# A change to a kernel

A Trainium2 kernel in raw Bass for eight cores. Each change is traced through the code before it is run; then its result is given, and at the end why.

## The inputs

The reference program's inputs, by name, type and shape, before any split over the cores:

~~~text
L0_attn_x: float32 [4, 4096, 1024]
L0_attn_Wd: float32 [1024, 1024]
L0_attn_bd: float32 [1024]
L0_attn_Wi: float32 [1024, 1024]
L0_attn_bi: float32 [1024]
L0_attn_gamma: float32 [1024]
L0_attn_beta: float32 [1024]
L0_ffn_router_w: float32 [1024, 8]
L0_ffn_w1: float32 [8, 1024, 4096]
L0_ffn_b1: float32 [8, 4096]
L0_ffn_w2: float32 [8, 4096, 1024]
L0_ffn_b2: float32 [8, 1024]
L0_ffn_gamma: float32 [8, 1024]
L0_ffn_beta: float32 [8, 1024]
~~~

## The kernel

This version passes the check below. Parts that the changes do not touch are left out, as marked.

~~~python
import numpy as np
from contextlib import ExitStack
import concourse.bass as bass
import concourse.mybir as mybir
from concourse.bass import IndirectOffsetOnAxis
from concourse.bass_utils import run_bass_kernel_spmd
F32 = mybir.dt.float32
BF16 = mybir.dt.bfloat16
I32 = mybir.dt.int32
U32 = mybir.dt.uint32
AF = mybir.ActivationFunctionType
ALU = mybir.AluOpType
AX = mybir.AxisListType
D = 1024
FC = 8
FF = 4096
E = 8
T_ALL = 4096
T_OWN = 2048
ST = 512
NT = T_ALL // ST
OWN0 = NT // 2
NU = T_ALL // 128
NV = T_OWN // 128
U0 = NU - NV
BLK = 256
NB = (2 * T_OWN + E * (BLK - 1)) // BLK
NCH = 16
CH = 2048
NCA = 12
# ... lines 31 to 42 left out
def constants():
# ... lines 44 to 51 left out
    c[:, C_TOK:C_P] = p + 128 * np.arange(NV)
    c[:, C_P:] = p
    return c
def build_nc():
    nc = bass.Bass("TRN2", target_bir_lowering=False)
    def din(name, shape):
        return nc.dram_tensor(name, shape, F32, kind="ExternalInput").ap()
# ... lines 59 to 64 left out
    abet = din("abet", [1, D])
    rw = din("rw", [128, FC * E])
    w1t = din("w1t", [E * NCH * 128, CH])
    w2t = din("w2t", [E * NCH * 128, CH])
# ... lines 69 to 72 left out
    ids = nc.dram_tensor("ids_scr", [E * T_OWN, 2], F32, kind="Internal").ap()
# ... lines 74 to 77 left out
    def sem(name):
        return stack.enter_context(nc.semaphore(name))
    def sems(name, n):
        return [sem(f"{name}{i}") for i in range(n)]
    def sb(name, shape, dt, scope=stack):
        return scope.enter_context(nc.sbuf_tensor(name, shape, dt))
    idb, cst, gbl, lrw = sem("idb"), sem("cst"), sem("gbl"), sem("lrw")
    wdi, w1p, w1q, w2p = sems("wdi", FC), sem("w1p"), sem("w1q"), sems("w2p", 4)
    xl, xp_ld, xo, xns = sems("xl", XB), sems("xp_ld", 4), sems("xo", 4), sems("xns", 3)
    idz, dmp, scat = sem("idz"), sem("dmp"), sem("scat")
    idl, xgl, b1l, rowl, yadd = sems("idl", 3), sems("xgl", 3), sems("b1l", 2), sem("rowl"), sem("yadd")
    w1l, w2l = sems("w1l", NCH), sems("w2l", NCH)
    xtt, dimm, stt_, rtt, rtr, rnk, cntm = (
        sem("xtt"), sem("dimm"), sem("stt_"), sem("rtt"), sem("rtr"), sem("rnk"), sem("cntm"))
    tT, w1m, w2m, w2h = sem("tT"), sem("w1m"), sem("w2m"), sem("w2h")
    xnd, xte, diev, xxd, xn2, rte, gsg, gel = (
# ... lines 94 to 104 stand in the diff
    ones_b = sb("ones_b", [128, 128], BF16)
    cstf = sb("cstf", [128, C_N], F32)
    sel_c = sb("sel_c", [128, 1], F32)
    bd_c = sb("bd_c", [128, FC], F32)
    bi_c = sb("bi_c", [128, FC], F32)
    rw_b = sb("rw_b", [128, FC * E], BF16)
    cum = sb("cum", [128, E], BF16)
    cnt = sb("cnt", [128, E], F32)
# ... lines 113 to 116 left out
    rs1 = sb("rs1", [128, NU], F32)
    nm1 = sb("nm1", [128, NU], F32)
    rp1 = sb("rp1", [128, NV], F32)
    st2c = sb("st2c", [128, 2 * NV], F32)
    bst = sb("bst", [128, 12], F32)
    mv_s = [sb(f"mv_s{i}", [128, 2], F32) for i in range(2)]
    mv_m = [sb(f"mv_m{i}", [128, 2], F32) for i in range(2)]
    rss = [sb(f"rss{i}", [128, 1], F32) for i in range(2)]
# ... lines 125 to 128 left out
    lg = sb("lg", [128, E], F32)
    mx = sb("mx", [128, E], F32)
    ix = sb("ix", [128, E], U32)
    ixf = sb("ixf", [128, 2 * NV], F32)
    dgap = sb("dgap", [128, NV], F32)
    m12 = [sb(f"m12_{i}", [128, 2 * E], F32) for i in range(2)]
    mb = [sb(f"mb{i}", [128, E], BF16) for i in range(2)]
    rsel = sb("rsel", [128, 2 * E], F32)
    rsum = sb("rsum", [128, 2], F32)
    slot = sb("slot", [128, 2 * NV], I32)
    tg = sb("tg", [128, NV * 4], F32)
# ... lines 140 to 167 left out
    w1a = sb("w1a", [128, NCA * CH], BF16)
    pall = stack.enter_context(nc.psum_tensor("pall", [128, 4096], F32))
    def bank(i, n=1):
        return pall[:, i * 512:(i + n) * 512]
    ssm = ExitStack()
    wdi_b = sb("wdi_b", [128, 2 * FC * D], BF16, ssm)
# ... lines 174 to 176 left out
    dec = [sb(f"dec_{i}", [128, ST], F32, ssm) for i in range(2)]
    inj = [sb(f"inj_{i}", [128, ST], F32, ssm) for i in range(2)]
    states = [sb(f"states_{i}", [128, FC * ST], F32, ssm) for i in range(2)]
    xp = [sb(f"xp_{i}", [128, D], F32, ssm) for i in range(4)]
    xr = [sb(f"xr_{i}", [128, D], BF16, ssm) for i in range(3)]
    xn2T = [sb(f"xn2T_{i}", [128, D], BF16, ssm) for i in range(2)]
    gam_r = sb("gam_r", [128, D], F32, ssm)
    bet_r = sb("bet_r", [128, D], F32, ssm)
    ssm.close()
    ffn = ExitStack()
    w1b = sb("w1b", [128, (NCH - NCA) * CH], BF16, ffn)
    w2sb = sb("w2sb", [128, NCH * CH], BF16, ffn)
    hT = [sb(f"hT_{i}", [128, 32 * BLK], BF16, ffn) for i in range(2)]
    xrow = [[sb(f"xrow_{i}_{h}", [128, D], BF16, ffn) for h in range(2)] for i in range(3)]
    xT = sb("xT", [128, FC * BLK], BF16, ffn)
# ... lines 192 to 197 stand in the diff
        return idsb[:, (2 * j + h) * 2:(2 * j + h) * 2 + 2]
    with nc.Block() as block:
        @block.sync
        def _(y):
# ... lines 202 to 205 left out
            def load_xp(v):
                if v >= 4:
                    y.wait_ge(xo[v % 4], 16 * (v // 4))
                    y.wait_ge(xn2, v - 3)
                u = U0 + v
                y.dma_start(xp[v % 4][:], ssm_x[u * 128:(u + 1) * 128, :]).then_inc(xp_ld[v % 4], 16)
            def store_mid(v):
                y.wait_ge(ymid, v + 1)
                y.dma_start(out[v * 128:(v + 1) * 128, :], xp[v % 4][:]).then_inc(xo[v % 4], 16)
            def store_xn2(v):
                y.wait_ge(xn2, v + 1)
                y.dma_start(xn2d[v * 128:(v + 1) * 128, :], xr[v % 3][:]).then_inc(xns[v % 3], 16)
# ... lines 218 to 239 stand in the diff
            def then(ins):
                ins.then_inc(p_seq, 1)
                chain[0] += 1
                q.wait_ge(p_seq, chain[0])
            def root(of_mv, eps):
                then(q.tensor_scalar(p_h[:], of_mv[:, 1:2], eps, 0.5, ALU.add, ALU.mult))
                then(q.tensor_scalar(p_y[:].bitcast(I32), p_h[:].bitcast(I32), -0.5, SEED,
                                     ALU.mult, ALU.add))
                for i in range(3):
                    if i:
                        then(q.tensor_scalar(p_y[:], p_t[:], 1.5, p_y[:], ALU.subtract, ALU.mult))
                    then(q.tensor_scalar(p_t[:], p_y[:], p_h[:], p_y[:], ALU.mult, ALU.mult))
            def root_of_states(v):
                q.wait_ge(mvs, v + 1)
                root(mv_s[v % 2], EPS1)
                q.tensor_scalar(rss[v % 2][:], p_t[:], 1.5, p_y[:], ALU.subtract, ALU.mult
                                ).then_inc(rsd, 1)
                q.wait_ge(rsd, v + 1)
            def norm_of_xmid(v):
                to = st2c[:, 2 * v:2 * v + 2]
                q.wait_ge(mvm, v + 1)
                root(mv_m[v % 2], EPS1)
                then(q.tensor_scalar(to[:, 0:1], p_t[:], 1.5, p_y[:], ALU.subtract, ALU.mult))
                q.tensor_scalar(to[:, 1:2], mv_m[v % 2][:, 0:1], -1.0, to[:, 0:1],
# ... lines 264 to 277 stand in the diff
                    q.indirect_dma_start(
                        ids, IndirectOffsetOnAxis(slot[:, 2 * v + c:2 * v + c + 1], 0),
# ... lines 280 to 286 stand in the diff
            q.dma_start(lower_b[:], lower_dram).then_inc(lrw, 16)
# ... lines 288 to 315 stand in the diff
                    q.indirect_dma_start(id_of(j, h), None, ids,
                                         IndirectOffsetOnAxis(idxx[:, 2 * j + h:2 * j + h + 1], 0),
                                         bounds_check=slot_rows, oob_is_err=False).then_inc(idl[j % 3], 16)
            def tokens_of(j):
                q.wait_ge(idl[j % 3], 32 * (j // 3 + 1))
                q.tensor_copy(idxt[:, 2 * j:2 * j + 2],
                              idsb[:, 4 * j:4 * j + 4].rearrange("p (h w) -> p h w", h=2)[:, :, 1]
                              ).then_inc(idc, 1)
                q.wait_ge(idc, j + 1)
# ... lines 325 to 341 left out
            def add_out(j, halves):
                for h in halves:
                    at = 2 * j + h
                    then(q.tensor_scalar(idxo[:, at:at + 1], id_of(j, h)[:, 1:2], fil[:, at:at + 1],
                                         dump[:, at:at + 1], ALU.mult, ALU.add))
                for h in halves:
# ... lines 348 to 350 left out
                    q.indirect_dma_start(out, IndirectOffsetOnAxis(idxo[:, 2 * j + h:2 * j + h + 1], 0),
                                         tb[h][:], None, bounds_check=out_rows,
                                         compute_op=ALU.add).then_inc(yadd, 16)
            def gather_w(dst, table, signal, j, c):
                at = j * NCH + c
                q.indirect_dma_start(dst, None, table, IndirectOffsetOnAxis(idxw[:, at:at + 1], 0),
                                     bounds_check=w_rows, oob_is_err=False).then_inc(signal, 16)
            q.wait_ge(scat, 32 * NV)
            q.wait_ge(tbx, 1)
            gather_ids(0)
            gather_ids(1)
            for i in range(4):
                q.wait_ge(xo[i], 16 * (NV // 4))
            for i in range(3):
                q.wait_ge(xns[i], 16 * ((NV - i + 2) // 3))
            q.wait_ge(dmp, 32)
# ... lines 367 to 372 stand in the diff
                    gather_ids(i + 2)
                if i + 1 < NB:
                    tokens_of(i + 1)
# ... lines 376 to 386 left out
                if 1 <= i < NB:
                    for c in range(NCH):
                        q.wait_ge(w2m, NCH * (i - 1) + c + 1)
                        gather_w(w2sb[:, c * CH:(c + 1) * CH], w2t, w2l[c], i, c)
            q.wait_ge(yadd, 32 * NB)
        @block.tensor
        def _(t):
            def transpose_x(u):
# ... lines 395 to 400 stand in the diff
                                      xn[u % 2][:, kk * 128:(kk + 1) * 128], ident_b[:])
                ins.then_inc(xtt, 1)
            def products(k, m):
                if k == 0:
# ... lines 405 to 458 stand in the diff
                        t.wait_ge(xte, 4 * (k + 1))
                    products(k, 2 * s)
                if step == 20:
# ... lines 462 to 481 stand in the diff
                if j > 0:
                    t.wait_ge(xTe, j)
                to = bank(6, 2).bitcast(BF16)
                for kk in range(FC):
                    for h in range(2):
                        at = kk * BLK + h * 128
                        ins = t.transpose(to[:, at:at + 128],
                                          xrow[j % 3][h][:, kk * 128:(kk + 1) * 128], ident_b[:])
                ins.then_inc(tT, 1)
            def up(j):
                t.wait_ge(xTe, j + 1)
                for m in range(32):
# ... lines 494 to 504 left out
                    for kk in range(FC):
                        at = ((m % 2) * FC + kk) * 128
                        ins = t.matmul(pall[:, (m % 2) * 512:(m % 2) * 512 + BLK], w[:, at:at + 128],
                                       xT[:, kk * BLK:(kk + 1) * BLK],
                                       start=(kk == 0), stop=(kk == FC - 1))
                    ins.then_inc(w1m, 1)
            def down_half(j, kk, h):
                for dh in range(2):
                    at = kk * D + dh * 512
                    ins = t.matmul(bank(2 + 2 * h + dh),
                                   hT[j % 2][:, kk * BLK + h * 128:kk * BLK + (h + 1) * 128],
                                   w2sb[:, at:at + 512], start=(kk == 0), stop=(kk == 31))
                return ins
            def w2_there(j, c):
                if j > 0:
                    t.wait_ge(w2l[c], 16 * j)
                else:
                    t.wait_ge(w2p[c // 4], 16)
            def down(j):
# ... lines 524 to 526 left out
                for c in range(NCH):
                    w2_there(j, c)
                    for kk in (2 * c, 2 * c + 1):
                        for h in range(2):
                            ins = down_half(j, kk, h)
                    ins.then_inc(w2m, 1)
                    if c == 10 and j + 2 < NB:
                        transpose_block(j + 2)
            def last_down(j):
                t.wait_ge(gel, 32 * (j + 1))
                t.wait_ge(psv, 2 * j)
                for h in range(2):
                    for kk in range(32):
                        if h == 0 and kk % 2 == 0:
                            w2_there(j, kk // 2)
                        ins = down_half(j, kk, h)
                    ins.then_inc(w2h, 1)
# ... lines 544 to 551 left out
        def _(s):
            s.dma_start(bd_c[:], bd).then_inc(cst, 16)
            s.dma_start(bi_c[:], bi).then_inc(cst, 16)
# ... lines 555 to 557 left out
            s.dma_start(gam_r[:], agam[0].partition_broadcast(128)).then_inc(gbl, 16)
            s.dma_start(bet_r[:], abet[0].partition_broadcast(128)).then_inc(gbl, 16)
            def norm_x(u):
                s.wait_ge(sts, u // 4 + 1)
                if u >= 2:
                    s.wait_ge(xtt, u - 1)
                s.activation(xn[u % 2][:], x1[u % XB][:], AF.Identity, bias=nm1[:, u:u + 1],
                             scale=rs1[:, u:u + 1]).then_inc(xnd, 1)
            def keep_xT(u):
                k, sub = u // 4, u % 4
                s.wait_ge(xtt, u + 1)
                if k >= 2:
                    s.wait_ge(dimm, 16 * (k - 1))
                s.activation(
# ... lines 572 to 586 stand in the diff
                s.wait_ge(xp_ld[v % 4], 16 * (v // 4 + 1))
                s.activation(xp[v % 4][:], xp[v % 4][:], AF.Identity, bias=nm1[:, u:u + 1],
                             scale=rp1[:, v:v + 1]).then_inc(xxd, 1)
            def norm_xmid(v):
                s.wait_ge(st2, v + 1)
                if v >= 3:
                    s.wait_ge(xns[v % 3], 16 * (v // 3))
                    s.wait_ge(rtt, v - 2)
                s.activation(xr[v % 3][:], xp[v % 4][:], AF.Identity,
                             bias=st2c[:, 2 * v + 1:2 * v + 2], scale=st2c[:, 2 * v:2 * v + 1]
                             ).then_inc(xn2, 1)
            def keep_xn2T(v):
# ... lines 599 to 635 stand in the diff
                if i >= 2:
                    s.wait_ge(w2m, NCH * (i - 1))
                for m in range(32):
                    s.wait_ge(w1m, 32 * i + m + 1)
                    s.activation(hT[i % 2][:, m * BLK:(m + 1) * BLK],
                                 pall[:, (m % 2) * 512:(m % 2) * 512 + BLK], AF.Gelu,
                                 bias=b1c[i % 2][:, m:m + 1]).then_inc(gel, 1)
        @block.vector
        def _(v_):
            done = [None]
            count = {}
            def ends(ins, of=v_seq):
                count[of] = count.get(of, 0) + 1
                ins.then_inc(of, 1)
                done[0] = (of, count[of])
            def after():
                v_.wait_ge(*done[0])
            def moments(src, of_bst, to, signal=v_seq):
                after()
                ends(v_.bn_stats(of_bst[:, 0:6], src[:, 0:512]))
                ends(v_.bn_stats(of_bst[:, 6:12], src[:, 512:1024]))
                after()
                ends(v_.bn_aggr(to, of_bst[:]), signal)
            def moments_of_x(u):
                s = u % 4
                v_.wait_ge(xl[u % XB], 16 * (u // XB + 1))
                moments(x1[u % XB], bst, mv_x[:, 2 * s:2 * s + 2])
            def norms_of_x(g):
                m_ = mv_x[:].rearrange("p (s w) -> p s w", w=2)
                rs, nm = rs1[:, 4 * g:4 * g + 4], nm1[:, 4 * g:4 * g + 4]
                after()
                ends(v_.tensor_scalar(n_h[:], m_[:, :, 1], EPS1, 0.5, ALU.add, ALU.mult))
                after()
                ends(v_.tensor_scalar(n_y[:].bitcast(I32), n_h[:].bitcast(I32), -0.5, SEED,
                                      ALU.mult, ALU.add))
                for i in range(3):
                    after()
                    ends(v_.tensor_tensor(n_t[:], n_y[:], n_y[:], ALU.mult))
                    after()
                    ends(v_.tensor_tensor(n_t[:], n_t[:], n_h[:], ALU.mult))
                    after()
                    ends(v_.scalar_tensor_tensor(n_y[:] if i < 2 else rs, n_t[:], 1.5, n_y[:],
                                                 ALU.subtract, ALU.mult))
                after()
                if 4 * g >= U0:
                    ends(v_.tensor_scalar(rp1[:, 4 * g - U0:4 * g - U0 + 4], rs, 1.0, None, ALU.add))
                ends(v_.scalar_tensor_tensor(nm, m_[:, :, 0], -1.0, rs, ALU.mult, ALU.mult), sts)
            def scan(k, m):
                n = 8 * k + m
                if k == OWN0 and m == 0:
                    v_.wait_ge(cst, 80)
                    after()
                    ends(v_.tensor_scalar(carry[:], states[(k - 1) % 2][:, ST - 1::ST], sel_c[:, 0:1],
                                          None, ALU.mult))
# ... lines 690 to 692 left out
                v_.wait_ge(diev, 2 * n + 2)
# ... lines 694 to 697 left out
                else:
                    first = states[(k - 1) % 2][:, m * ST + ST - 1:m * ST + ST]
                ends(v_.tensor_tensor_scan(states[k % 2][:, m * ST:(m + 1) * ST], dec[n % 2][:],
# ... lines 701 to 716 stand in the diff
                moments(x, bst, mv_m[v % 2][:], mvm)
            def choose(v):
# ... lines 719 to 725 stand in the diff
                ends(v_.max_index(ix[:], mx[:], lg[:]))
                after()
                ends(v_.tensor_copy(two, ix[:, 0:2]))
                ends(v_.tensor_tensor(dgap[:, v:v + 1], mx[:, 0:1], mx[:, 1:2], ALU.subtract), dv)
                after()
                ends(v_.tensor_tensor(m_, cstf[:, C_IOTA:C_IOTA + E].unsqueeze(1).to_broadcast([128, 2, E]),
                                      two.unsqueeze(2).to_broadcast([128, 2, E]), ALU.is_equal))
                after()
                ends(v_.tensor_tensor(mb[v % 2][:], m_[:, 0], m_[:, 1], ALU.add), mvv)
            def place(v):
# ... lines 736 to 744 stand in the diff
                after()
                ends(v_.scalar_tensor_tensor(slot[:, 2 * v:2 * v + 2], ixf[:, 2 * v:2 * v + 2],
                                             float(T_OWN), rsum[:], ALU.mult, ALU.add), slv)
            v_.memset(ones_b[:], 1.0)
            v_.memset(ones8[:], 1.0)
            ends(v_.memset(cum[:], 0.0), v_init)
            for u in range(4):
                moments_of_x(u)
            norms_of_x(0)
# ... lines 754 to 785 stand in the diff
                return a.rearrange("p (j e) -> p j e", e=E)
            scr = hT[1][:].bitcast(F32)
            le, oh, tj = (scr[:, i * NB * E:(i + 1) * NB * E] for i in range(3))
# ... lines 789 to 795 stand in the diff
                                  cstf[:, C_THR:C_JJ].rearrange("p (e i) -> p e i", e=E), ALU.is_gt))
            after()
            ends(v_.tensor_reduce(nbe[:], cmpe.rearrange("p (e i) -> p e i", e=E), AX.X, ALU.add))
            after()
            ends(v_.tensor_scalar(nbe[:], nbe[:], 1.0, None, ALU.add))
            after()
            ends(v_.tensor_tensor_scan(inc_[:], ones8[:], nbe[:], 0.0, ALU.mult, ALU.add))
# ... lines 803 to 808 left out
            ends(v_.tensor_reduce(ej[:], grid(le), AX.X, ALU.add))
            ends(v_.tensor_tensor(grid(tj), grid(le), by_block(nbe[:]), ALU.mult))
# ... lines 811 to 813 left out
            ends(v_.tensor_reduce(exj[:], grid(tj), AX.X, ALU.add))
            after()
            ends(v_.tensor_tensor(grid(tj), grid(oh), by_block(cnt[:]), ALU.mult))
            ends(v_.scalar_tensor_tensor(r0[:], exj[:], -float(BLK), cstf[:, C_JV:C_HP], ALU.mult, ALU.add))
            after()
            ends(v_.tensor_reduce(nj[:], grid(tj), AX.X, ALU.add))
            ends(v_.scalar_tensor_tensor(row0[:], ej[:], float(T_OWN), r0[:], ALU.mult, ALU.add))
            after()
            ends(v_.tensor_tensor(rem[:], nj[:], r0[:], ALU.subtract))
            hp = cstf[:, C_HP:C_WC].unsqueeze(1).to_broadcast([128, NB, 2])
            def halves(a):
                return a[:].rearrange("p (j h) -> p j h", h=2)
            def per_half(a):
                return a[:].unsqueeze(2).to_broadcast([128, NB, 2])
            ends(v_.tensor_tensor(halves(idxf), per_half(row0), hp, ALU.add))
            after()
            ends(v_.tensor_tensor(halves(inv), hp, per_half(rem), ALU.is_ge))
            ends(v_.tensor_scalar(idxb1[:], ej[:], 128.0, cstf[:, C_P:C_N], ALU.mult, ALU.add))
            after()
            ends(v_.scalar_tensor_tensor(idxx[:], inv[:], float(BIG), idxf[:], ALU.mult, ALU.add), tbx)
# ... lines 834 to 836 left out
            ends(v_.tensor_scalar(chg[:, 1:NB], chg[:, 1:NB], -float(BIG), float(BIG), ALU.mult, ALU.add))
# ... lines 838 to 844 left out
            ends(v_.tensor_tensor(
                idxw[:].rearrange("p (j c) -> p j c", c=NCH)[:, 1:NB],
                wbase[:, 1:NB].unsqueeze(2).to_broadcast([128, NB - 1, NCH]),
                cstf[:, C_WC:C_TOK].unsqueeze(1).to_broadcast([128, NB - 1, NCH]), ALU.add), tbw)
            def keep_block(j):
# ... lines 850 to 852 left out
                ends(v_.tensor_copy(xT[:], bank(6, 2).bitcast(BF16)), xTe)
            def residual(j, h):
                after()
                ends(v_.tensor_tensor(tb[h][:], bank(2 + 2 * h, 2), rowc[:, 0:D], ALU.add))
                after()
                ends(v_.tensor_tensor(tb[h][:], tb[h][:], xrow[j % 3][h][:], ALU.add), psv)
            def normalise(j, h):
                y = rs2[:]
                moments(tb[h], bst2, mv2[:])
                after()
                ends(v_.tensor_scalar(v_h[:], mv2[:, 1:2], EPS2, 0.5, ALU.add, ALU.mult))
                ends(v_.scalar_tensor_tensor(tb[h][:], tb[h][:], mv2[:, 0:1], rowc[:, D:2 * D],
                                             ALU.subtract, ALU.mult))
                after()
                ends(v_.tensor_scalar(y.bitcast(I32), v_h[:].bitcast(I32), -0.5, SEED, ALU.mult, ALU.add))
                for _ in range(3):
                    after()
                    ends(v_.scalar_tensor_tensor(v_t[:], y, v_h[:], y, ALU.mult, ALU.mult))
                    after()
                    ends(v_.scalar_tensor_tensor(y, v_t[:], 1.5, y, ALU.subtract, ALU.mult))
                after()
                ends(v_.scalar_tensor_tensor(tb[h][:], tb[h][:], y, rowc[:, 2 * D:3 * D], ALU.mult, ALU.add))
                after()
                ends(v_.tensor_scalar(tb[h][:], tb[h][:], id_of(j, h)[:, 0:1], None, ALU.mult), yv)
            def finish(j):
                v_.wait_ge(w2m, NCH * (j + 1))
                v_.wait_ge(rowl, 16 * (j + 1))
                if j > 0:
                    v_.wait_ge(yadd, 32 * j)
                for h in range(2):
                    residual(j, h)
                for h in range(2):
                    normalise(j, h)
# ... lines 886 to 894 stand in the diff
                v_.wait_ge(w2h, h + 1)
                residual(NB - 1, h)
# ... lines 897 to 903 left out
def kernel(L0_attn_x, L0_attn_Wd, L0_attn_bd, L0_attn_Wi, L0_attn_bi,
# ... lines 905 to 915 left out
    common = {
# ... lines 917 to 920 left out
        "abet": np.ascontiguousarray(f32(L0_attn_beta).reshape(1, D)),
        "rw": np.ascontiguousarray(
            f32(L0_ffn_router_w).reshape(FC, 128, E).transpose(1, 0, 2)).reshape(128, FC * E),
        "w1t": np.ascontiguousarray(w1).reshape(E * NCH * 128, CH),
        "w2t": np.ascontiguousarray(w2).reshape(E * NCH * 128, CH),
# ... lines 926 to 945 left out
~~~

## The check

Each version is built for the chip and then run in the instruction-level simulator with its race detector on. The run must end, and the outputs must be finite and agree with the reference within bounds. A version can fail by a data race, a semaphore race, a deadlock, NaN or inf, wrong values, a read of memory that it has not written, or a refusal by the build. The simulator fills memory that was never written with NaN and refuses most reads of bytes that still belong to an earlier tile.

## Change 1, to the kernel above

~~~diff
--- before.py
+++ after.py
@@ -94,11 +94,11 @@
         sem("xnd"), sem("xte"), sem("diev"), sem("xxd"), sem("xn2"), sem("rte"), sem("gsg"), sem("gel"))
     v_seq, v_init, sts, scn, mvs, ymid, mvm = (
         sem("v_seq"), sem("v_init"), sem("sts"), sem("scn"), sem("mvs"), sem("ymid"), sem("mvm"))
-    lgv, dv, mvv, slv, cumv, tbx, tbw = (
-        sem("lgv"), sem("dv"), sem("mvv"), sem("slv"), sem("cumv"), sem("tbx"), sem("tbw"))
+    lgv, dv, mvv, slv, tbx, tbw = (
+        sem("lgv"), sem("dv"), sem("mvv"), sem("slv"), sem("tbx"), sem("tbw"))
     xTe, psv, yv = sem("xTe"), sem("psv"), sem("yv")
-    bta, zer, p_seq, rsd, st2, idc = (
-        sem("bta"), sem("zer"), sem("p_seq"), sem("rsd"), sem("st2"), sem("idc"))
+    bta = sems("bta", 2)
+    zer, p_seq, rsd, st2, idc = sem("zer"), sem("p_seq"), sem("rsd"), sem("st2"), sem("idc")
     ident_f = sb("ident_f", [128, 128], F32)
     ident_b = sb("ident_b", [128, 128], BF16)
     lower_b = sb("lower_b", [128, 128], BF16)
@@ -192,6 +192,8 @@
     b1c = [sb(f"b1c_{i}", [128, 32], F32, ffn) for i in range(2)]
     tb = [sb(f"tb_{h}", [128, D], F32, ffn) for h in range(2)]
     rowc = sb("rowc", [128, 3 * D], F32, ffn)
+    def tokens_psum(v):
+        return bank(4 + 2 * (v % 2), 2).rearrange("p (b f) -> p b f", f=512)
     def w1_chunk(c):
         return w1a[:, c * CH:(c + 1) * CH] if c < NCA else w1b[:, (c - NCA) * CH:(c - NCA + 1) * CH]
     def id_of(j, h):
@@ -218,22 +220,22 @@
             for u in range(6):
                 load_x(u)
             y.wait_ge(zer, 1)
-            y.dma_start(ids.rearrange("(p a) w -> p a w", p=128),
-                        tg[:, 0:2].unsqueeze(1).to_broadcast([128, 128, 2])).then_inc(idz, 16)
+            y.dma_start(ids.rearrange("(p a) w -> p (a w)", p=128), w1a[:, 0:512].bitcast(F32)
+                        ).then_inc(idz, 16)
             y.wait_ge(gbl, 32)
             for h in range(2):
                 y.dma_start(out[T_OWN + h * 128:T_OWN + (h + 1) * 128, :], bet_r[:]).then_inc(dmp, 16)
             for u in range(6, 10):
                 load_x(u)
-            for t in range(NU + 6):
+            for t in range(NU + 7):
                 if t + 10 < NU:
                     load_x(t + 10)
-                if 0 <= t - 21 < NV:
-                    store_mid(t - 21)
-                if 0 <= t - 17 < NV:
-                    load_xp(t - 17)
                 if 0 <= t - 22 < NV:
-                    store_xn2(t - 22)
+                    store_mid(t - 22)
+                if 0 <= t - 19 < NV:
+                    load_xp(t - 19)
+                if 0 <= t - 23 < NV:
+                    store_xn2(t - 23)
         @block.gpsimd
         def _(q):
             chain = [0]
@@ -264,14 +266,13 @@
                                 ALU.mult, ALU.mult).then_inc(st2, 1)
             def add_beta(v):
                 q.wait_ge(xxd, v + 1)
-                q.tensor_tensor(xp[v % 4][:], xp[v % 4][:], bet_r[:], ALU.add).then_inc(bta, 1)
+                q.dma_start(xp[v % 4][:], abet[0].partition_broadcast(128), accum_op=ALU.add
+                            ).then_inc(bta[v % 2], 16)
             slot_rows, own_rows, b1_rows = (
                 q.to_reg(E * T_OWN - 1), q.to_reg(T_OWN - 1), q.to_reg(E * 128 - 1))
             w_rows, row_rows, out_rows = (
                 q.to_reg(E * NCH * 128 - 1), q.to_reg(E - 1), q.to_reg(T_OWN + BLK - 1))
             def scatter_ids(v):
-                if v == 0:
-                    q.wait_ge(idz, 16)
                 q.wait_ge(slv, v + 1)
                 q.wait_ge(gsg, v + 1)
                 for c in range(2):
@@ -280,7 +281,7 @@
                         tg[:, 4 * v + 2 * c:4 * v + 2 * c + 2], None, bounds_check=slot_rows,
                         oob_is_err=False).then_inc(scat, 16)
             q.dma_start(ident_b[:], ident_dram).then_inc(idb, 16)
-            q.memset(tg[:], 0.0).then_inc(zer, 1)
+            q.memset(w1a[:, 0:512], 0.0).then_inc(zer, 1)
             for m in range(FC):
                 q.dma_start(wdi_b[:, m * 2048:(m + 1) * 2048], WdWi[m * 128:(m + 1) * 128, :]
                             ).then_inc(wdi[m], 16)
@@ -288,28 +289,31 @@
             q.dma_start(rw_b[:], rw).then_inc(lrw, 16)
             q.memset(idsb[:], 0.0).then_inc(zer, 1)
             q.wait_ge(gbl, 32)
-            for t in range(NU + 8):
+            def first_w2(i):
+                q.dma_start(w2sb[:, i * 4 * CH:(i + 1) * 4 * CH].rearrange("p (c f) -> p c f", c=4),
+                            w2t[i * 512:(i + 1) * 512, :].rearrange("(c p) f -> p c f", p=128)
+                            ).then_inc(w2p[i], 16)
+            for t in range(NU + 10):
                 if 2 <= t < 2 + NCA:
                     c = t - 2
+                    if c == 0:
+                        q.wait_ge(idz, 16)
                     q.dma_start(w1_chunk(c), w1t[c * 128:(c + 1) * 128, :]).then_inc(w1p, 16)
+                if 0 <= t - 21 < NV:
+                    root_of_states(t - 21)
+                if 0 <= t - 22 < NV:
+                    norm_of_xmid(t - 22)
                 if 0 <= t - 20 < NV:
-                    root_of_states(t - 20)
-                if 0 <= t - 19 < NV:
-                    add_beta(t - 19)
-                if 0 <= t - 23 < NV:
-                    scatter_ids(t - 23)
+                    add_beta(t - 20)
+                if 0 <= t - 26 < NV:
+                    scatter_ids(t - 26)
                 if t == NU:
                     q.wait_ge(dimm, 16 * NT)
                     q.dma_start(w1b[:].rearrange("p (c f) -> p c f", c=NCH - NCA),
                                 w1t[NCA * 128:NCH * 128, :].rearrange("(c p) f -> p c f", p=128)
                                 ).then_inc(w1q, 16)
-                    for i in range(4):
-                        q.dma_start(
-                            w2sb[:, i * 4 * CH:(i + 1) * 4 * CH].rearrange("p (c f) -> p c f", c=4),
-                            w2t[i * 512:(i + 1) * 512, :].rearrange("(c p) f -> p c f", p=128)
-                        ).then_inc(w2p[i], 16)
-                if 0 <= t - 20 < NV:
-                    norm_of_xmid(t - 20)
+                if t in (NU + 2, NU + 4):
+                    first_w2((t - NU) // 2 - 1)
             q.wait_ge(zer, 2)
             def gather_ids(j):
                 for h in range(2):
@@ -367,6 +371,8 @@
             tokens_of(0)
             gather_x(0)
             gather_b1(0)
+            first_w2(2)
+            first_w2(3)
             q.wait_ge(tbw, 1)
             for i in range(NB + 2):
                 if i + 2 < NB:
@@ -395,6 +401,8 @@
                 t.wait_ge(xnd, u + 1)
                 if u > 0:
                     t.wait_ge(xte, u)
+                if u >= 28:
+                    t.wait_ge(rte, u - 27)
                 to = bank(0).bitcast(BF16)
                 for kk in range(FC):
                     ins = t.transpose(to[:, kk * 128:(kk + 1) * 128],
@@ -405,54 +413,54 @@
                     t.wait_ge(wdi[m], 16)
                 for which in range(2):
                     i = 16 * k + 2 * m + which
-                    if i >= 3:
-                        t.wait_ge(diev, i - 2)
+                    if i >= 2:
+                        t.wait_ge(diev, i - 1)
                     for kk in range(FC):
                         at = ((m * 2 + which) * FC + kk) * 128
-                        ins = t.matmul(bank(1 + i % 3), wdi_b[:, at:at + 128],
+                        ins = t.matmul(bank(1 + i % 2), wdi_b[:, at:at + 128],
                                        xnT[k % 2][:, kk * ST:(kk + 1) * ST],
                                        start=(kk == 0), stop=(kk == FC - 1))
                     ins.then_inc(dimm, 1)
             def transpose_states(v):
                 k, s = OWN0 + v // 4, v % 4
                 t.wait_ge(scn, 8 * (k + 1))
-                if v > 0:
-                    t.wait_ge(ymid, v)
+                if v >= 2:
+                    t.wait_ge(ymid, v - 1)
+                to = tokens_psum(v)
                 for m in range(FC):
                     at = m * ST + s * 128
-                    ins = t.transpose(pall[:, 5 * 512 + m * 128:5 * 512 + (m + 1) * 128],
+                    ins = t.transpose(to[:, m // 4, m % 4 * 128:(m % 4 + 1) * 128],
                                       states[k % 2][:, at:at + 128], ident_f[:])
                 ins.then_inc(stt_, 1)
             def transpose_xn2(v):
                 t.wait_ge(xn2, v + 1)
+                t.wait_ge(xte, min(v + 28, NU))
                 if v > 0:
                     t.wait_ge(rte, v)
-                to = bank(7).bitcast(BF16)
+                to = bank(0).bitcast(BF16)
                 for kk in range(FC):
                     ins = t.transpose(to[:, kk * 128:(kk + 1) * 128],
                                       xr[v % 3][:, kk * 128:(kk + 1) * 128], ident_b[:])
                 ins.then_inc(rtt, 1)
             def route(v):
                 t.wait_ge(rte, v + 1)
-                if v > 0:
-                    t.wait_ge(slv, v)
                 for kk in range(FC):
-                    ins = t.matmul(pall[:, 4 * 512:4 * 512 + E], xn2T[v % 2][:, kk * 128:(kk + 1) * 128],
+                    ins = t.matmul(pall[:, 3 * 512:3 * 512 + E], xn2T[v % 2][:, kk * 128:(kk + 1) * 128],
                                    rw_b[:, kk * E:(kk + 1) * E], start=(kk == 0), stop=(kk == FC - 1))
                 ins.then_inc(rtr, 1)
             def rank(v):
                 t.wait_ge(mvv, v + 1)
                 if v > 0:
-                    t.wait_ge(cumv, v)
-                to = pall[:, 4 * 512 + 64:4 * 512 + 64 + E]
+                    t.wait_ge(slv, v)
+                to = pall[:, 3 * 512 + 64:3 * 512 + 64 + E]
                 ins = t.matmul(to, lower_b[:], mb[v % 2][:], start=True, stop=(v == 0))
                 if v > 0:
                     ins = t.matmul(to, ones_b[:], cum[:], start=False, stop=True)
                 ins.then_inc(rnk, 1)
             t.wait_ge(idb, 16)
-            for u in range(4):
+            for u in range(5):
                 transpose_x(u)
-            for step in range(NU + 8):
+            for step in range(NU + 9):
                 k, s = step // 4, step % 4
                 if step < NU:
                     if s == 0:
@@ -462,20 +470,20 @@
                     t.wait_ge(cst, 80)
                     t.wait_ge(lrw, 32)
                     t.wait_ge(v_init, 1)
+                if 0 <= step - 25 < NV:
+                    rank(step - 25)
+                if 0 <= step - 24 < NV:
+                    route(step - 24)
                 if 0 <= step - 23 < NV:
-                    rank(step - 23)
-                if step + 4 < NU:
-                    transpose_x(step + 4)
+                    transpose_xn2(step - 23)
+                if step < NU:
+                    products(k, 2 * s + 1)
+                if step + 5 < NU:
+                    transpose_x(step + 5)
                 if 0 <= step - 20 < NV:
                     transpose_states(step - 20)
-                if 0 <= step - 21 < NV:
-                    transpose_xn2(step - 21)
-                if step < NU:
-                    products(k, 2 * s + 1)
-                if 0 <= step - 22 < NV:
-                    route(step - 22)
             t.wait_ge(slv, NV)
-            t.matmul(pall[:, 4 * 512 + 128:4 * 512 + 128 + E], ones_b[:], cum[:],
+            t.matmul(pall[:, 3 * 512 + 128:3 * 512 + 128 + E], ones_b[:], cum[:],
                      start=True, stop=True).then_inc(cntm, 1)
             def transpose_block(j):
                 t.wait_ge(xgl[j % 3], 32 * (j // 3 + 1))
@@ -572,15 +580,17 @@
                     xnT[k % 2][:].rearrange("p (kk t) -> p kk t", kk=FC)[:, :, sub * 128:(sub + 1) * 128],
                     bank(0).bitcast(BF16).rearrange("p (kk t) -> p kk t", kk=FC), AF.Copy
                 ).then_inc(xte, 1)
-            def gate_and_input(k, m):
+            def gate(k, m):
                 n = 8 * k + m
                 s.wait_ge(dimm, 2 * n + 1)
                 if n >= 2:
                     s.wait_ge(scn, n - 1)
-                s.activation(dec[n % 2][:], bank(1 + (2 * n) % 3), AF.Sigmoid, bias=bd_c[:, m:m + 1]
+                s.activation(dec[n % 2][:], bank(1), AF.Sigmoid, bias=bd_c[:, m:m + 1]
                              ).then_inc(diev, 1)
+            def injected(k, m):
+                n = 8 * k + m
                 s.wait_ge(dimm, 2 * n + 2)
-                s.activation(inj[n % 2][:], bank(1 + (2 * n + 1) % 3), AF.Identity, bias=bi_c[:, m:m + 1]
+                s.activation(inj[n % 2][:], bank(2), AF.Identity, bias=bi_c[:, m:m + 1]
                              ).then_inc(diev, 1)
             def skip_x(v):
                 u = U0 + v
@@ -599,37 +609,40 @@
                 s.wait_ge(rtt, v + 1)
                 if v >= 2:
                     s.wait_ge(rtr, v - 1)
-                s.activation(xn2T[v % 2][:], bank(7).bitcast(BF16), AF.Copy).then_inc(rte, 1)
+                s.activation(xn2T[v % 2][:], bank(0).bitcast(BF16), AF.Copy).then_inc(rte, 1)
             def gates(v):
                 s.wait_ge(dv, v + 1)
                 s.activation(tg[:, 4 * v:4 * v + 1], dgap[:, v:v + 1], AF.Sigmoid)
                 s.activation(tg[:, 4 * v + 2:4 * v + 3], dgap[:, v:v + 1], AF.Sigmoid, scale=-1.0
                              ).then_inc(gsg, 1)
-            for u in range(4):
+            for u in range(5):
                 norm_x(u)
                 if u > 0:
                     keep_xT(u - 1)
-            keep_xT(3)
             s.wait_ge(cst, 80)
             s.wait_ge(v_init, 2)
-            for step in range(NU + 8):
+            for step in range(NU + 9):
                 k, sub = step // 4, step % 4
                 if step + 4 < NU:
-                    norm_x(step + 4)
+                    keep_xT(step + 4)
+                if step + 5 < NU:
+                    norm_x(step + 5)
                 if step < NU:
-                    gate_and_input(k, 2 * sub)
-                if 0 <= step - 21 < NV:
-                    norm_xmid(step - 21)
-                if step + 4 < NU:
-                    keep_xT(step + 4)
+                    gate(k, 2 * sub)
+                if 0 <= step - 20 < NV:
+                    skip_x(step - 20)
+                if step < NU:
+                    injected(k, 2 * sub)
                 if 0 <= step - 23 < NV:
-                    gates(step - 23)
+                    keep_xn2T(step - 23)
                 if step < NU:
-                    gate_and_input(k, 2 * sub + 1)
-                if 0 <= step - 21 < NV:
-                    keep_xn2T(step - 21)
-                if 0 <= step - 18 < NV:
-                    skip_x(step - 18)
+                    gate(k, 2 * sub + 1)
+                if 0 <= step - 25 < NV:
+                    gates(step - 25)
+                if step < NU:
+                    injected(k, 2 * sub + 1)
+                if 0 <= step - 22 < NV:
+                    norm_xmid(step - 22)
             s.wait_ge(tbx, 1)
             for i in range(NB):
                 s.wait_ge(b1l[i % 2], 16 * (i // 2 + 1))
@@ -701,16 +714,24 @@
                                            inj[n % 2][:], first, ALU.mult, ALU.add), scn)
             def moments_of_states(v):
                 v_.wait_ge(stt_, v + 1)
-                moments(bank(5, 2), bst, mv_s[v % 2][:], mvs)
+                src = tokens_psum(v)
+                after()
+                ends(v_.bn_stats(bst[:, 0:6], src[:, 0]))
+                ends(v_.bn_stats(bst[:, 6:12], src[:, 1]))
+                after()
+                ends(v_.bn_aggr(mv_s[v % 2][:], bst[:]), mvs)
             def mid(v):
                 x = xp[v % 4]
-                after()
-                ends(v_.scalar_tensor_tensor(bank(5, 2), bank(5, 2), mv_s[v % 2][:, 0:1], gam_r[:],
+                st = tokens_psum(v)
+                def pair(a):
+                    return a[:].rearrange("p (b f) -> p b f", b=2)
+                after()
+                ends(v_.scalar_tensor_tensor(st, st, mv_s[v % 2][:, 0:1], pair(gam_r),
                                              ALU.subtract, ALU.mult))
-                v_.wait_ge(bta, v + 1)
+                v_.wait_ge(bta[v % 2], 16 * (v // 2 + 1))
                 v_.wait_ge(rsd, v + 1)
                 after()
-                ends(v_.scalar_tensor_tensor(x[:], bank(5, 2), rss[v % 2][:], x[:], ALU.mult, ALU.add),
+                ends(v_.scalar_tensor_tensor(pair(x), st, rss[v % 2][:], pair(x), ALU.mult, ALU.add),
                      ymid)
                 if v >= 2:
                     v_.wait_ge(st2, v - 1)
@@ -719,7 +740,7 @@
                 m_ = m12[v % 2][:].rearrange("p (c e) -> p c e", c=2)
                 two = ixf[:, 2 * v:2 * v + 2]
                 v_.wait_ge(rtr, v + 1)
-                ends(v_.tensor_copy(lg[:], pall[:, 4 * 512:4 * 512 + E]), lgv)
+                ends(v_.tensor_copy(lg[:], pall[:, 3 * 512:3 * 512 + E]), lgv)
                 after()
                 ends(v_.max(mx[:], lg[:]))
                 after()
@@ -736,9 +757,9 @@
                 m_ = m12[v % 2][:].rearrange("p (c e) -> p c e", c=2)
                 r_ = rsel[:].rearrange("p (c e) -> p c e", c=2)
                 v_.wait_ge(rnk, v + 1)
-                ends(v_.tensor_tensor(cum[:], cum[:], mb[v % 2][:], ALU.add), cumv)
+                ends(v_.tensor_tensor(cum[:], cum[:], mb[v % 2][:], ALU.add))
                 ends(v_.tensor_tensor(
-                    r_, pall[:, 4 * 512 + 64:4 * 512 + 64 + E].unsqueeze(1).to_broadcast([128, 2, E]), m_,
+                    r_, pall[:, 3 * 512 + 64:3 * 512 + 64 + E].unsqueeze(1).to_broadcast([128, 2, E]), m_,
                     ALU.mult))
                 after()
                 ends(v_.tensor_reduce(rsum[:], r_, AX.X, ALU.add))
@@ -754,32 +775,31 @@
             for u in range(4, 8):
                 moments_of_x(u)
             norms_of_x(1)
+            moments_of_x(8)
             v_.wait_ge(cst, 80)
-            v_.wait_ge(zer, 1)
-            v_.wait_ge(idz, 16)
             ends(v_.tensor_copy(
                 tg[:].rearrange("p (v c w) -> p v c w", c=2, w=2)[:, :, :, 1],
                 cstf[:, C_TOK:C_TOK + NV].unsqueeze(2).to_broadcast([128, NV, 2])), v_init)
-            for step in range(NU + 8):
+            for step in range(NU + 10):
                 k, s = step // 4, step % 4
+                if 0 <= step - 21 < NV:
+                    moments_of_states(step - 21)
                 if step < NU:
                     scan(k, 2 * s)
-                if step + 8 < NU:
-                    moments_of_x(step + 8)
-                if 0 <= step - 20 < NV:
-                    moments_of_states(step - 20)
+                if step + 9 < NU:
+                    moments_of_x(step + 9)
+                if 0 <= step - 24 < NV:
+                    choose(step - 24)
+                if 0 <= step - 25 < NV:
+                    place(step - 25)
                 if step < NU:
                     scan(k, 2 * s + 1)
-                if 0 <= step - 23 < NV:
-                    place(step - 23)
-                if 0 <= step - 22 < NV:
-                    choose(step - 22)
-                if 0 <= step - 20 < NV:
-                    if step == 20:
+                if 0 <= step - 21 < NV:
+                    if step == 21:
                         v_.wait_ge(gbl, 32)
-                    mid(step - 20)
-                if s == 3 and step + 8 < NU:
-                    norms_of_x((step + 8) // 4)
+                    mid(step - 21)
+                if s == 2 and step + 9 < NU:
+                    norms_of_x((step + 9) // 4)
             def by_block(a):
                 return a.unsqueeze(1).to_broadcast([128, NB, E])
             def grid(a):
@@ -789,7 +809,7 @@
             cmpe = scr[:, 3 * NB * E:3 * NB * E + 56]
             v_.wait_ge(cntm, 1)
             after()
-            ends(v_.tensor_copy(cnt[:], pall[:, 4 * 512 + 128:4 * 512 + 128 + E]))
+            ends(v_.tensor_copy(cnt[:], pall[:, 3 * 512 + 128:3 * 512 + 128 + E]))
             after()
             ends(v_.tensor_tensor(cmpe.rearrange("p (e i) -> p e i", e=E),
                                   cnt[:].unsqueeze(2).to_broadcast([128, E, 7]),
@@ -886,9 +906,9 @@
             keep_block(0)
             keep_block(1)
             for i in range(2, NB + 1):
-                finish(i - 2)
                 if i < NB:
                     keep_block(i)
+                finish(i - 2)
             v_.wait_ge(rowl, 16 * NB)
             v_.wait_ge(yadd, 32 * (NB - 1))
             for h in range(2):
~~~

### Trace

1. Hunks in order.
 - Semaphores: `cumv` dropped, `bta` becomes two.
 - `tokens_psum(v)`: banks 4,5 for even v, 6,7 for odd.
 - Sync: `ids` zeroed from `w1a[:, 0:512]`; the store and load lags grow.
 - Pool: `add_beta` becomes an accumulating DMA; the `idz` wait moves; the `tg` memset becomes a `w1a` memset; lags reorder; `first_w2` splits the w2 loads.
 - Tensor: bank 0 is shared by x and xn2 transposes, products use banks 1,2, routing moves to bank 3, waits change.
 - Scalar: `gate_and_input` splits; the order changes.
 - Vector: 3-D token views, `place` after `choose`, norms at s == 2.
 - Tail: `keep_block(i)` goes before `finish(i - 2)`.

2. `cumv` removed: does `rank` still see a finished `cum`? `place` issues the cum add and the `r_` product, both on `v_seq`. The next `after()` needs the count that includes both, then the reduce, then `slv`. `rank(v)` waits `slv, v`, so the add of place(v-1) is complete. place(v) rewrites `cum` after `rnk, v + 1`. Ordered both ways.

3. Zeroing of ids. `w1a[:, 0:512]` in BF16 bitcasts to [128, 256] F32. `ids` is 16384 x 2, and as `p (a w)` it is 128 x 256, so shapes match. The Pool memset raises `zer` to 1 and Sync waits for it. The first w1 chunk overwrites those columns only after `q.wait_ge(idz, 16)` at c == 0. Scatters follow at t = 26 on the same queue, after that wait.

4. Is any of `tg` now read unwritten? The Vector copy fills columns 4v+1 and 4v+3; `gates` fills 4v and 4v+2. The scatter reads 4v to 4v+3 after `gsg` and `slv`, and the Scalar loop starts behind `v_init, 2`. Every column has a writer.

5. `add_beta(v)` waits `xxd, v + 1`, so the Scalar write to `xp` has finished before the read-modify-write. The DMA page of the Trainium skill ties accumulation to GpSimd and says nothing holds the bytes in between, so other accesses must stay away. `mid` waits `bta[v % 2]` at 16·(v//2+1): v=0 16, v=1 16 on the other semaphore, v=2 32, v=15 128. Can v and v+2 be in flight together on one semaphore? At t = v+22 Pool runs `norm_of_xmid(v)` before `add_beta(v+2)`. It waits `mvm, v + 1`, which mid(v) raises only after its own `bta` wait. One in flight per semaphore. The destination names each element once; the broadcast is on the source.

6. Bank 0. Transposes x(0..27) are issued before step 23. xn2(0) at step 23 waits `xte` 28, so x(27) has been evacuated. x(28), later in that step, waits `rte` 1. xn2(1) waits `xte` 29, x(29) waits `rte` 2; x(31) at step 26 waits `rte` 4, and xn2(4) waits `xte` 32. After that `rte, v` alone suffices. Each write follows the Scalar read of the previous content.

7. Could that alternation deadlock? In Scalar step s, keep_xT(s+4) needs x(s+4) from Tensor step s-1. xn2(s-23) needs that and norm_xmid(s-23), the end of Scalar step s-1. keep_xn2T(s-23) comes after `gate` and `injected`, whose `products(k, 2s)` Tensor issued earlier in its step. x(s+5) then needs norm_x(s+5), early in Scalar step s. Every dependence points backward.

8. Products: i uses bank 1 + i%2 and waits `diev, i - 1`, which counts the evacuation of i-2. Even i is always a gate (bank 1) and odd i an input (bank 2), matching the readers. Old bank 3 is no longer touched by products.

9. Bank 3 holds both router results, and the PSUM page of the Trainium skill makes any two engines in one bank and quadrant a collision. Suspicion: `route(v)` lost its `slv` wait, so it may write while place(v-1) reads. Tensor order in a step is rank(v-1), then route(v). Vector order is choose(v), then place(v-1). choose(v) waits `rtr, v + 1`, so place(v-1) reads only after route(v) completes. The next write, rank(v), waits `mvv, v + 1` and `slv, v`, so both reads are done. Step 25: rank(0), route(1), choose(1), place(0); step 26: rank(1) waits `slv` 1. At step 40 only rank(15) remains. The count matmul waits `slv, NV`. The reorder stands in for the dropped wait.

10. With choose(v) before place(v-1), do the buffers survive? `m12` and `mb` alternate on v % 2, and `ixf` has a column pair per v. choose(v) overwrites the pair of v-2, whose place ran a step earlier.

11. Token banks: transpose_states(v) waits `ymid, v - 1` from v = 2, so mid(v-2) has finished with that pair. The slice `to[:, m // 4, ...]` is 128 F32 columns inside one bank. `bn_stats` reads 512 per bank, and `pair` gives [128, 2, 512] on both sides with one PSUM tensor input.

12. Vector and Pool cycle: mid(v) at step v+21 needs `rsd` from root(v), first in Pool t = v+21, which needs `mvs` raised earlier in that Vector step. It needs `bta` from t = v+20, after skip_x(v) at Scalar step v+20, after load_xp(v) at Sync t = v+19. That load's `xo` comes from store_mid(v-4) at t = v+18 (ymid from Vector step v+17), and its `xn2` from Scalar step v+18. No cycle.

13. Norms: step 2 has moments up to x(11), then norms_of_x(2); Scalar step 3 normalises x(8). The last is step 22, group 7. x(12) enters mv_x slot 0 at step 3, after those norms. Loop ends: scatter(15) at t = 41 of 42, place(15) at 40 of 42, rank(15) at 40 of 41, store_xn2(15) at 38 of 39. Nothing is cut off.

14. `first_w2` indices: t = 34 gives 0, t = 36 gives 1, then 2 and 3. Each issues later than before, still behind `dimm, 16 * NT`, to the same bytes, and Tensor waits `w2p[c // 4]`. Lines 174-176, the tiles underneath, are left out.

15. Banks across phases: transpose_block(0) writes 6,7, last read by mid(15). Its gather follows Pool's `xo` waits, and store_mid(15) waited `ymid` 16. Banks 0-5 are behind `xTe` and `gel`, after Vector left its loop.

16. Tail: keep_block(i) before finish(i-2) makes finish depend on transpose_block(i), issued at c == 10 of down(i-2). That needs `xTe` i and gather_x(i), whose ring slot was freed by finish(i-3), already done. down(i-1) presumably needs finish(i-2), but keep_block(i) does not need down(i-1). Lines 376-386, 524-526, 544-551 and 850-852 are left out; the printed lines show no cycle.

17. Weighing: no fault followed. The riskiest new access is place(v-1) reading bank 3 against route(v), closed by `v_.wait_ge(rtr, v + 1)` in the preceding choose(v). Residual doubt lies in the left-out tail lines and in `accum_op`, on whose spelling the Trainium skill does not say. The forecast is a pass.

Verdict before the run: it passes the check (chance of passing: 86 in 100).

### Result

The version passed the check. It also gave the right result on a Trainium2 chip.

## Why change 1 passed

A near version failed with a semaphore race:

~~~text
SemaphoreRace: DVE (I-18274) waits for semaphore $216 bta >= 16, which can be met by Pool (I-255) (incremented it to 16) and also by Pool (I-274) (incremented it to 32): on hardware the wait may pass after either.
~~~

From that version to this one (the hunks that bear on the fault; 7 others are left out):

~~~diff
--- before.py
+++ after.py
@@ -95,9 +95,9 @@
     v_seq, v_init, sts, scn, mvs, ymid, mvm = (
         sem("v_seq"), sem("v_init"), sem("sts"), sem("scn"), sem("mvs"), sem("ymid"), sem("mvm"))
-    lgv, dv, mvv, slv, cumv, tbx, tbw = (
-        sem("lgv"), sem("dv"), sem("mvv"), sem("slv"), sem("cumv"), sem("tbx"), sem("tbw"))
+    lgv, dv, mvv, slv, tbx, tbw = (
+        sem("lgv"), sem("dv"), sem("mvv"), sem("slv"), sem("tbx"), sem("tbw"))
     xTe, psv, yv = sem("xTe"), sem("psv"), sem("yv")
-    bta, zer, p_seq, rsd, st2, idc = (
-        sem("bta"), sem("zer"), sem("p_seq"), sem("rsd"), sem("st2"), sem("idc"))
+    bta = sems("bta", 2)
+    zer, p_seq, rsd, st2, idc = sem("zer"), sem("p_seq"), sem("rsd"), sem("st2"), sem("idc")
     ident_f = sb("ident_f", [128, 128], F32)
     ident_b = sb("ident_b", [128, 128], BF16)
@@ -269,5 +268,5 @@
                 q.wait_ge(xxd, v + 1)
                 q.dma_start(xp[v % 4][:], abet[0].partition_broadcast(128), accum_op=ALU.add
-                            ).then_inc(bta, 16)
+                            ).then_inc(bta[v % 2], 16)
             slot_rows, own_rows, b1_rows = (
                 q.to_reg(E * T_OWN - 1), q.to_reg(T_OWN - 1), q.to_reg(E * 128 - 1))
@@ -730,5 +729,5 @@
                 ends(v_.scalar_tensor_tensor(st, st, mv_s[v % 2][:, 0:1], pair(gam_r),
                                              ALU.subtract, ALU.mult))
-                v_.wait_ge(bta, 16 * (v + 1))
+                v_.wait_ge(bta[v % 2], 16 * (v // 2 + 1))
                 v_.wait_ge(rsd, v + 1)
                 after()
~~~

The place that could most easily break is the beta add. It was a Pool `tensor_tensor` adding 1 to `bta`; it is now a DMA whose completion adds 16. Pool issues `add_beta(v+1)` after `root_of_states(v)`, which waits, beyond Pool's own counts, only for `mvs`, and after `norm_of_xmid(v-1)`, which waits for `mid(v-1)`. `mvs` is raised before `mid(v)` waits for `bta`, so none of these waits covers the DMA of v, and the DMAs of v and v+1 can be in flight together.

The near version gave both one `bta`. Its message says the wait for 16 can be met by I-255 (to 16) and by I-274 (to 32); in the printed lines only `add_beta` raises `bta`, by 16 each time, so these are the DMAs of v = 0 and v = 1.

The rule comes from the message and from the Trainium skill's DMA page: up to 16 engines finish independently, so two DMAs in flight on one semaphore can fill each other's count in a wait for only one of them, and the page's advice is one semaphore for each in-flight buffer.

Here `.then_inc(bta[v % 2], 16)` and `v_.wait_ge(bta[v % 2], 16 * (v // 2 + 1))` separate neighbours. DMAs v and v+2 still share one semaphore, but Pool runs `norm_of_xmid(v)` before `add_beta(v+2)`. Its `q.wait_ge(mvm, v + 1)` passes only after `mid(v)` has consumed the count of v.

The trace in hindsight. Step 5 decided it: it asked whether v and v+2 can share a semaphore and closed that with `mvm, v + 1`; the waits recount to 16, 16, 32 and 128 for v = 0, 1, 2 and 15. It did not spell out that v and v+1 overlap, which is why two semaphores are needed. Step 9 rightly closed bank 3 by the order of `choose` before `place`. Steps 14 to 16 leaned on left-out lines, and step 16 on "presumably needs finish(i-2)". The pass settles the doubt about `accum_op` and shows no hang in the tail, in the simulator and, by the separate chip result, on the chip.

To carry over. When a compute instruction becomes a DMA but keeps its semaphore, find how many such DMAs can be in flight before each wait. Where a wait asks for the count of the first alone, check that any two sharing a semaphore are separated by a wait that follows the consumer of the first, or by a wait for the completion of the first.
